# A change to a kernel

A Trainium2 kernel in raw Bass. Each change is traced through the code before it is run; then its result is given, and at the end why.

## The inputs

From the reference program:

~~~python
kernel_name = 'mk_metaformer_d2_conv_nchw256_r4_7bec02'
~~~

The reference program's inputs, by name, type and shape:

~~~text
x: float32 [16, 64, 16, 16]
L0_conv_w_qkv: float32 [768, 64]
L0_conv_w_out: float32 [64, 256]
L0_conv_b_out: float32 [64]
L0_ffn_W_gat: float32 [64, 16]
L0_ffn_att_src: float32 [4, 4]
L0_ffn_att_dst: float32 [4, 4]
L0_ffn_b_gat: float32 [16]
L0_ffn_ln_gamma: float32 [16]
L0_ffn_ln_beta: float32 [16]
L0_ffn_W1: float32 [4, 64, 128]
L0_ffn_b1: float32 [4, 128]
L0_ffn_W2: float32 [4, 128, 64]
L0_ffn_b2: float32 [4, 64]
L0_ffn_edge_index: int32 [2, 262144]
L1_conv_W_qkv: float32 [384, 64]
L1_conv_W_out: float32 [64, 128]
L1_conv_b_out: float32 [64]
L1_conv_g_norm: float32 [64]
L1_conv_g_out: float32 [64]
L1_ffn_Wg: float32 [64, 8]
L1_ffn_bg: float32 [8]
L1_ffn_W1: float32 [8, 64, 256]
L1_ffn_b1: float32 [8, 256]
L1_ffn_W2: float32 [8, 256, 64]
L1_ffn_b2: float32 [8, 64]
~~~

## The kernel

This version passes the check below. Parts that the changes do not touch are left out, as marked.

~~~python
import math
from contextlib import ExitStack
import concourse.bass as bass
from concourse import mybir
F32 = mybir.dt.float32
BF16 = mybir.dt.bfloat16
F16 = mybir.dt.float16
FP8 = mybir.dt.float8e4
I32 = mybir.dt.int32
ALU = mybir.AluOpType
ACT = mybir.ActivationFunctionType
X = mybir.AxisListType.X
RMAX = bass.bass_isa.ReduceOp.max
P = 128
B, C, HW = 16, 64, 256
NODES = B * HW
NT = NODES // P
QT = 8
NQ = NT // QT
QB = 4
HEADS, NE0 = 4, 4
F0 = HEADS * NE0
# ... lines 23 to 32 left out
EB = 8
NBLK = GC // EB
RB = 6
# ... lines 36 to 46 left out
FV = F0 + HEADS
FS = HEADS + F0
# ... lines 49 to 51 left out
HEAD_DIM = 32
LN_C_EPS, LN_T_EPS, LN_EPS, RMS_EPS = 1e-6, 1e-5, 1e-5, 1e-12
# ... lines 54 to 57 left out
def crossing(f):
    lo, hi = 0.0, 4.0 * GC
    for _ in range(60):
# ... lines 61 to 83 left out
def metaformer(nc, ins, table_s, table_d, out):
    (x, w_qkv0, w_out0, b_out0, W_gat, att_src, att_dst, b_gat, ln_gamma, ln_beta, W1_0, b1_0, W2_0, b2_0,
     edges, w_qkv1, w_out1, b_out1, g_norm, g_out, Wg, bg, W1_1, b1_1, W2_1, b2_1) = ins
    with ExitStack() as ctx:
        def sb(name, shape, dt=F32):
            return ctx.enter_context(nc.sbuf_tensor(name, shape, dt))
        sems = {}
        def sem(name):
            if name not in sems:
                sems[name] = ctx.enter_context(nc.semaphore(name))
            return sems[name]
# ... lines 95 to 97 left out
        zeros = sb("zeros", [P, 512], BF16)
        ones = sb("ones", [3, P], BF16)
        b2row = sb("b2row", [3, (NE0 + 1) * C])
        b2bias = sb("b2bias", [3, (NE0 + 1) * C], BF16)
        iota_i = sb("iota_i", [P, P], I32)
        iota = sb("iota", [P, P])
        ones_i = sb("ones_i", [P, 1], I32)
        cnt = sb("cnt", [P, LO])
        digit_row = sb("digit_row", [P, 2, C])
        iota_v = sb("iota_v", [P, NV], F16)
        row_i = sb("row_i", [P, 1], I32)
# ... lines 109 to 115 stand in the diff
        wo0 = sb("wo0", [C, 256])
        wo1 = sb("wo1", [C, P])
        b1r0 = sb("b1r0", [NE0, P])
        b1r1 = sb("b1r1", [NE1 * NH1, P])
        wkvT0 = sb("wkvT0", [C, 512])
        wqkvT1 = sb("wqkvT1", [C, 384])
        cols = sb("cols", [P, 3 * C + NE0 + NE1 * NH1])
        woT0 = cols[:, 0:2 * C].rearrange("p (g c) -> p g c", g=2)
        woT1 = cols[:, 2 * C:3 * C].rearrange("p (g c) -> p g c", g=1)
        b1c0 = cols[:, 3 * C:3 * C + NE0]
        b1c1 = cols[:, 3 * C + NE0:]
        wgat = sb("wgat", [C, FS + HEADS])
        attr = sb("attr", [C, 2, F0])
        attm = sb("attm", [C, 2, F0])
# ... lines 130 to 138 left out
        bo1 = sb("bo1", [P, C])
        go1 = sb("go1", [P, C])
        gn1 = sb("gn1", [C, 1])
        gat_rows = sb("gat_rows", [P, 3, F0])
        xt = sb("xt", [P, NT, C])
        xn = sb("xn", [P, NT, C])
        sq = sb("sq", [P, NT, C])
        num = sb("num", [P, 2, NT, FV])
        red = sb("red", [P, 8, NT])
# ... lines 148 to 154 left out
        oute = sb("oute", [P, NT, NE0, C])
# ... lines 156 to 158 left out
        ekt = big[:, 2048:4096].rearrange("p (a t n) -> p a t n", a=2, t=QT)
# ... lines 160 to 166 left out
        planes = code_words.bitcast(I32).rearrange("p (d n h w) -> p d n h w", d=2, h=2, w=8)
# ... lines 168 to 170 left out
        pairs = sq[:, :, :].rearrange("p t c -> p (t c)")[:, 0:2 * P].rearrange("p (k n) -> p k n", k=2)
# ... lines 172 to 174 left out
        words = wide[:, NT * NE0 * C - 4 * HC:].bitcast(I32).rearrange("p (k n) -> p k n", k=4)
# ... lines 176 to 181 left out
        dst_all = sb("dst_all", [P, EC], I32)
# ... lines 183 to 185 left out
        ebi = big[:, 8192:12288].bitcast(I32).rearrange("p (a n) -> p a n", a=2)
        live, key2 = wide[:, 2 * EC:3 * EC], wide[:, 3 * EC:]
        dec = sb("dec", [P, 2, GC])
        deci = sb("deci", [P, 3, GC], I32)
        idx = sb("idx", [P, 2, GC], I32)
# ... lines 191 to 198 left out
        stage = sb("stage", [P, RB, 2, EB], I32)
        flagf = sb("flagf", [P, 2])
        flagi = sb("flagi", [P, 1], I32)
        tab_s = sb("tab_s", [P, NT, FS])
        tab_d = sb("tab_d", [P, NT, FD])
# ... lines 204 to 221 left out
        msg = sb("msg", [P, 2 * EB * FM], BF16)
        st = msg[:, :].rearrange("p (a j u f) -> p a j u f", a=2, j=EB, u=2)
        bounds = msg[:, 0:4 * GC].bitcast(I32).rearrange("p (a c) -> p a c", a=2)
        pick = msg[0:3 * NE1, 0:NE1 * P].rearrange("p (e n) -> p e n", e=NE1)
        gparts = msg[:, NE1 * P:NE1 * P + NT * 3 * NE1].rearrange("p (t a e) -> p t a e", t=NT, a=3)
        nod = sb("nod", [P, 6, NT, HEADS])
        dres = nod[:, 5, :, :].rearrange("p (t u) h -> p t u h", u=2)
        sc = iota_v[:, :].bitcast(F32).rearrange("p (k t e) -> p k t e", k=4, t=NT)
        rows_d = nc.dram_tensor("rows_dram", (GC, P), BF16, kind="Internal").ap()
        deal_d = nc.dram_tensor("deal_dram", ((CC + 1) * 2 * P,), F32, kind="Internal").ap()
        hid0 = xn[:, 0:XT0 * NE0 // C, :].rearrange("p t c -> p (t c)").rearrange("p (e n) -> p e n", e=NE0)
        block = ctx.enter_context(nc.Block())
        def hidden_bank(m):
            return PS[:, (0, 1, 2, 7)[m % 4], :]
        def gates_turned(k):
            return PS[0:3 * NE1, 6, :].bitcast(BF16)
        def gates_of(n):
            return gT.rearrange("k (p i h j) -> k p h i j", p=4, i=4, h=2)[:, n // 2, n % 2, :, :]
        def queries(u):
# ... lines 241 to 248 stand in the diff
            return 2 * NQ if L == "c1" else 0
        def ffn0_half(n):
            s = n + 3
            return (s // 2, s % 2) if s < 2 * G0 else (None, None)
        def tokens_chunk(m):
            p, e, j, h = m // (2 * NE1 * NH1), m % (2 * NE1 * NH1) // (2 * NH1), m % (2 * NH1) // 2, m % 2
            return 2 * p + h, NH1 * e + j
        def bc(ap, axis, n):
            a = ap.unsqueeze(axis)
            shape = list(a.shape)
            shape[axis] = n
            return a.broadcast_to(shape)
# ... lines 261 to 274 left out
        def _(sp):
# ... lines 276 to 280 left out
            for dst, src in (
# ... lines 282 to 287 left out
            ):
                sp.dma_start(dst, src).then_inc(sem("conv_weights_in"), 16)
                n += 1
            assert n == 8
            for dst, src in (
# ... lines 293 to 300 left out
            ):
                sp.dma_start(dst, src).then_inc(sem("ffn0_weights_in"), 16)
                n += 1
            assert n == 17
            for dst, src in (
                (b2x3[0:NE1, :], b2_1), (b2x3[NE1:2 * NE1, :], b2_1), (b2x3[2 * NE1:, :], b2_1),
                (wg[0:C, :], Wg), (wg[C:P, :], Wg), (bgb[:, :], row(bg)),
                (bo1[:, :], row(b_out1)), (go1[:, :], row(g_out)),
                (gn1[:, :], g_norm.unsqueeze(1)),
            ):
                sp.dma_start(dst, src).then_inc(sem("layer1_weights_in"), 16)
# ... lines 312 to 348 left out
            sp.wait_ge(sem("sums_read"), 1)
# ... lines 350 to 362 left out
        def _(pool):
            nc.gpsimd.memset(ident[:, :], 0.0).then_inc(sem("const0"), 1)
            nc.gpsimd.iota(iota_i[:, :], [[1, P]], base=0, channel_multiplier=0).then_inc(sem("const0"), 1)
            nc.gpsimd.iota(row_i[:, :], [[1, 1]], base=0, channel_multiplier=1).then_inc(sem("const0"), 1)
            nc.gpsimd.iota(keys[:, 0:NV].bitcast(I32), [[1, NV]], base=0, channel_multiplier=0).then_inc(sem("const0"), 1)
            for n, ends in enumerate(EDGES):
                for k in range(2):
                    nc.gpsimd.iota(bounds[:, k, EB * n:EB * (n + 1)], [[-PER, EB]], base=ends[k],
                                   channel_multiplier=0).then_inc(sem("bounds_made"), 1)
            nc.gpsimd.memset(fold[:, :], 0.0).then_inc(sem("fold_steps"), 1)
            nc.gpsimd.memset(digit_row[:, :, :], 0.0).then_inc(sem("digit_rows"), 1)
            nc.gpsimd.memset(ones_i[:, :], 1).then_inc(sem("digit_rows"), 1)
# ... lines 375 to 381 stand in the diff
            pool.wait_ge(sem("digit_rows"), 2)
            at_digit = digit_row[:, :, :].rearrange("p a (h j w) -> p a h j w", h=2, j=4)
            nc.gpsimd.affine_select(out=at_digit, in_=at_digit, compare_op=ALU.not_equal, fill=1.0, base=0,
                                    pattern=[[-64, 2], [-32, 2], [-1, 4], [-4, 8]], channel_multiplier=1)\
                .then_inc(sem("digit_rows"), 1)
            for k in range(NPART):
                pool.wait_ge(sem("fold_steps"), k + 1)
                nc.gpsimd.affine_select(out=fold[:, :], in_=fold[:, :], compare_op=ALU.not_equal, fill=1.0,
                                        base=-FV * k, pattern=[[-NPART * FV, 2], [-1, FV]], channel_multiplier=1)\
                    .then_inc(sem("fold_steps"), 1)
            def split_weights():
                ws = [0]
                def split_step(ins):
                    ws[0] += 1
                    ins.then_inc(sem("split_steps"), 1)
                    pool.wait_ge(sem("split_steps"), ws[0])
                def split(src, n, parts, r0, r1):
                    split_step(nc.gpsimd.tensor_copy(parts[0], src))
                    split_step(nc.gpsimd.tensor_tensor(r0, src, parts[0], ALU.subtract))
                    split_step(nc.gpsimd.tensor_copy(parts[1], r0))
                    split_step(nc.gpsimd.tensor_tensor(r1, r0, parts[1], ALU.subtract))
                    split_step(nc.gpsimd.tensor_copy(parts[2], r1))
                pool.wait_ge(sem("layer1_weights_in"), 144)
# ... lines 405 to 424 stand in the diff
            for n in range(NBLK):
                if EB * n in (SLABS[0][0], SLABS[1][0]):
                    pool.wait_ge(sem("decoded"), 1 if n == 0 else 2)
                if n >= RB:
                    pool.wait_ge(sem("rows_used"), n - RB + 1)
                for j in range(EB):
                    c = EB * n + j
                    nc.gpsimd.indirect_dma_start(
                        gs[:, n % RB, j, :], None, table_s,
                        bass.IndirectOffsetOnAxis(idx_s[:, c:c + 1], axis=0)).then_inc(sem(f"rows_in{n % RB}"), 16)
# ... lines 435 to 439 left out
            with nc.gpsimd.If(left > 0):
                with nc.gpsimd.Fori(0, REST) as g:
                    pool.wait_ge(sem("decoded"), g + 3)
                    nc.gpsimd.sem_inc(sem("staging_seen"), 1)
                    with nc.gpsimd.Fori(0, NBLK // RB) as t:
                        for a in range(RB):
                            i = g * NBLK + t * RB + a
                            pool.wait_ge(sem("rows_used"), i + (NBLK - RB + 1))
                            nc.gpsimd.tensor_copy(stage[:, a, :, :], idx[:, :, bass.ds(t * (RB * EB) + a * EB, EB)])\
                                .then_inc(sem("staged"), 1)
                            pool.wait_ge(sem("staged"), i + 1)
                            nc.gpsimd.sem_inc(sem("staging_seen"), 1)
                            for j in range(EB):
                                nc.gpsimd.indirect_dma_start(
                                    gs[:, a, j, :], None, table_s,
                                    bass.IndirectOffsetOnAxis(stage[:, a, 0, j:j + 1], axis=0))\
                                    .then_inc(sem(f"rows_in{a}"), 16)
                                nc.gpsimd.indirect_dma_start(
# ... lines 458 to 488 stand in the diff
            nc.scalar.copy(cols[:, 0:3 * C], PS[:, 6, 0:3 * C]).then_inc(sem("weights_made"), 1)
            nc.scalar.copy(cols[:, 3 * C:], PS[:, 6, 3 * C:3 * C + NE0 + NE1 * NH1]).then_inc(sem("weights_made"), 1)
            def channel_major(stage, scale=None):
                for k in range(8):
                    act.wait_ge(sem("cm_turned"), chunks_before(stage) + k + 1)
                    src = PS[0:C, 6 + k % 2, :]
                    dst = xc[:, 512 * k:512 * (k + 1)]
                    if scale is None:
                        ins = nc.scalar.copy(dst, src)
                    else:
                        ins = nc.scalar.activation(dst, src, ACT.Copy, scale=scale)
                    ins.then_inc(sem("cm_xc"), 1)
            def pixel_softmax(L, G, yscale=1.0):
                N = NQ * G
                for u in range(N + 1):
# ... lines 504 to 510 left out
                    if u < N:
# ... lines 512 to 515 left out
                        for b in range(QB):
                            bank = 2 * (u % 2) + b // 2
                            nc.scalar.activation(ek[:, u % 2, HW * b:HW * (b + 1)],
                                                 PS[:, bank, HW * (b % 2):HW * (b % 2 + 1)],
                                                 ACT.Exp, bias=nmx[:, u, b:b + 1],
                                                 accum_out=ksum[:, g, QB * q + b:QB * q + b + 1])\
                                .then_inc(sem("att_kexp"), 1)
                    if u >= 1:
                        q, g = v // G, v % G
                        act.wait_ge(sem("att_ymade"), units_before(L) + v + 1)
                        nc.scalar.activation(Ys[L == "c1"][:, g, QB * q:QB * (q + 1), :],
                                             PS[0:C, 6, :].rearrange("p (b n) -> p b n", n=P), ACT.Copy, scale=yscale)\
                            .then_inc(sem("att_yv"), 1)
            channel_major("ln0")
            pixel_softmax("c0", 2)
            act.wait_ge(sem("keys_turned"), 1)
            for k, (a, b) in enumerate(KT):
                nc.scalar.copy(dealt[0:b - a, k, :].rearrange("p (a n) -> p a n", a=2),
                               bc(PS[0:b - a, 5, P * k:P * (k + 1)], 1, 2)).then_inc(sem("keys_copied"), 1)
            for h in range(2):
                act.wait_ge(sem("c0_mmade"), h + 1)
                nc.scalar.copy(MT[:, 8 * h:8 * (h + 1), :], PS[0:C, 6 + h, :].rearrange("p (b n) -> p b n", n=C))\
                    .then_inc(sem("c0_mt"), 1)
            act.wait_ge(sem("keys_turned"), 2)
            nc.scalar.copy(mixed, PS[:, 5, 0:CC]).then_inc(sem("keys_copied"), 1)
            def row_copy(k):
                a, b = SLABS[k]
# ... lines 543 to 549 stand in the diff
            scores = [PS[:, k, 0:16 * W24].rearrange("p (t f) -> p t f", f=W24) for k in range(2)]
            for k in range(2):
                nc.scalar.copy(tab_s[:, 16 * k:16 * (k + 1), :], scores[k][:, :, 0:FS]).then_inc(sem("tab_s_made"), 1)
            for k in range(2):
                nc.scalar.copy(tab_d[:, 16 * k:16 * (k + 1), 0:HEADS], scores[k][:, :, FS:W24])\
                    .then_inc(sem("tab_d_made"), 1)
            def edge_exps(i, b):
                act.wait_ge(sem("edge_scores"), i + 1)
                act.wait_ge(sem("const0"), 4)
                nc.scalar.activation(val[:, b, :, F0:FV], es[:, 2, :, :], ACT.Exp).then_inc(sem("edge_exps"), 1)
            def hidden_gelu0(k):
# ... lines 561 to 567 left out
            def count_copy(k, dst, src):
                act.wait_ge(sem("counts"), k + 1)
                nc.scalar.copy(dst, src).then_inc(sem("counts_copied"), 1)
# ... lines 571 to 592 left out
                    act.wait_ge(sem("node_scores"), k + 1)
                    nc.scalar.activation(nod[:, 2 + k, :, :], nod[:, k, :, :], ACT.Exp).then_inc(sem("node_exps"), 1)
                ffn0_of(*ffn0_half(n))
            act.wait_ge(sem("flag_made"), 1)
            left = nc.scalar.value_load(flagi[0:1, 0:1], min_val=0, max_val=1)
            with nc.scalar.If(left > 0):
                with nc.scalar.Fori(0, REST) as g:
                    with nc.scalar.Fori(0, NBLK // RB) as t:
                        for a in range(RB):
                            edge_exps(g * NBLK + t * RB + (NBLK + a), a % 2)
            act.wait_ge(sem("sums_made"), 1)
# ... lines 604 to 610 stand in the diff
                    act.wait_ge(sem("q_shifted"), u + 1)
                    nc.scalar.activation(qe(u), qe(u), ACT.Exp).then_inc(sem("q_exp"), 1)
                if u >= 1:
# ... lines 614 to 621 stand in the diff
            def hidden_gelu(m):
                act.wait_ge(sem("h1_made"), m + 1)
                if m >= RING:
                    act.wait_ge(sem("h1_used"), (m - RING) // 4 * 4 + 4)
                n, k = tokens_chunk(m)
                nc.scalar.activation(rings[m % RING], hidden_bank(m), ACT.Gelu,
                                     bias=b1c1[:, k:k + 1]).then_inc(sem("h1_gelu"), 1)
            for m in range(RING):
                hidden_gelu(m)
                if m == 1:
                    act.wait_ge(sem("gate_in1"), 1)
# ... lines 633 to 642 left out
        def _(pe):
# ... lines 644 to 646 left out
            for q in range(NQ):
                if q >= 2:
                    pe.wait_ge(sem("xt_made"), q - 1)
                for i in range(QT):
                    t = QT * q + i
# ... lines 652 to 666 left out
            def channel_major(stage, first):
                for k in range(8):
                    pe.wait_ge(sem(f"{stage}_xn"), k // 2 + 1)
                    if k >= 2:
                        pe.wait_ge(sem("cm_xc"), chunks_before(stage) + k - 1)
                    elif k == 0:
                        first()
                    for i in range(4):
                        ins = tr(PS[0:C, 6 + k % 2, P * i:P * (i + 1)], xn[:, 4 * k + i, :], ident[:, :])
                    ins.then_inc(sem("cm_turned"), 1)
            def keys_of(L, G, wk, stage, u):
                q, g = u // G, u % G
                pe.wait_ge(sem("cm_xc"), chunks_before(stage) + 2 * q + 2)
# ... lines 680 to 685 left out
            def context_of(L, G, u):
# ... lines 687 to 690 left out
                for i in range(QT):
# ... lines 692 to 697 left out
                for b in range(QB):
                    for s in range(2):
                        ins = mm(PS[0:C, 6, P * b:P * (b + 1)], xn[:, QT * q + 2 * b + s, :], ekt[:, u % 2, 2 * b + s, :],
                                 start=(s == 0), stop=(s == 1))
                ins.then_inc(sem("att_ymade"), 1)
            def attention(L, G, wk, wv, wo, stage, after=lambda u: None):
                N = NQ * G
                for u in range(N + 3):
                    if u < N:
                        keys_of(L, G, wk, stage, u)
# ... lines 708 to 725 left out
                    after(u)
            def after_weights():
                pe.wait_ge(sem("weights_made"), 4)
            channel_major("ln0", after_weights)
# ... lines 730 to 735 left out
            attention("c0", 2, lambda g: wkvT0[:, P * g:P * (g + 1)], lambda g: wkvT0[:, 256 + P * g:256 + P * (g + 1)],
                      woT0, "ln0", after=keys_dealt)
# ... lines 738 to 751 left out
            for q in range(NQ):
                mm(PS[:, q, :].rearrange("p (t c) -> p t c", c=C), ones[:, :], bc(b2bias[:, NE0 * C:], 1, QT),
                   start=True, stop=False, skip_group_check=True)
                for i in range(QT):
                    t = QT * q + i
# ... lines 757 to 765 left out
            channel_major("ln1", lambda: None)
            pe.wait_ge(sem("cm_xc"), chunks_before("ln1") + 8)
            pe.wait_ge(sem("wgat_made"), 2)
            W24 = FS + HEADS
            for t in range(NT):
# ... lines 771 to 788 left out
                pe.wait_ge(sem("const0"), 4)
# ... lines 790 to 885 left out
            ins.then_inc(sem("sums_made"), 1)
# ... lines 887 to 893 left out
            pe.wait_ge(sem("sums_read"), 1)
            for q in range(NQ):
                pe.wait_ge(sem("oute_gated"), q + 1)
                for e in range(NE0):
                    ins = mm(PS[:, q, :].rearrange("p (t c) -> p t c", c=C), ident[:, :],
                             oute[:, QT * q:QT * (q + 1), e, :], start=(e == 0), stop=(e == NE0 - 1))
                ins.then_inc(sem("oute_summed"), 1)
            channel_major("ln2", lambda: None)
            for u in range(8 + 2):
                if u < 8:
                    pe.wait_ge(sem("cm_xc"), chunks_before("ln2") + u + 1)
# ... lines 905 to 921 left out
            def output1(q):
                pe.wait_ge(sem("att_t"), units_before("c1") + q + 1)
                pe.wait_ge(sem("att_kexp"), QB * units_before("c1") + QB * NQ)
                for i in range(QT):
                    t = QT * q + i
                    ins = mm(PS[:, q, C * i:C * (i + 1)], qc[:, P * t:P * (t + 1)], T[:, 0, t // 2, :], start=True, stop=True)
                ins.then_inc(sem("c1_out"), 1)
            attention("c1", 1, lambda g: wqkvT1[:, P:2 * P], lambda g: wqkvT1[:, 2 * P:3 * P], woT1, "ln2",
                      after=lambda u: output1(u - NQ) if u >= NQ else None)
            output1(NQ - 1)
            for q in range(NQ):
                pe.wait_ge(sem("ln4_xn"), q + 1)
                for i in range(4):
                    t = QT * q + 2 * i
                    ins = tr(PS[:, 2 + q, P * i:P * (i + 1)], xn[:, t:t + 2, :].rearrange("p a c -> p (a c)"), ident[:, :])
# ... lines 937 to 939 left out
            for t in range(NT):
                r, i = slice(C * (t % 2), C * (t % 2 + 1)), t // 2
                ins = mm(PS[:, 3 + t % 2, NE1 * i:NE1 * (i + 1)], xq[r, P * i:P * (i + 1)], wg[r, :], start=True, stop=True)
            ins.then_inc(sem("logits_made"), 1)
            def hidden1(m):
# ... lines 945 to 947 left out
                r = slice(C * (n % 2), C * (n % 2 + 1))
# ... lines 949 to 957 left out
            def pair_bias(p):
# ... lines 959 to 961 left out
                for i in range(4):
                    for h in range(2):
                        mm(PS[C * h:C * (h + 1), 5 + p % 2, P * i:P * (i + 1)], xt[:, QT * p + 2 * i + h, :], ident[:, :],
# ... lines 965 to 1006 left out
        def _(dve):
            V = nc.vector
            steps = [0]
            def then(ins):
                steps[0] += 1
                ins.then_inc(sem("dve_steps"), 1)
                dve.wait_ge(sem("dve_steps"), steps[0])
            for g in range(4):
                s = slice(32 * g, 32 * g + 32)
# ... lines 1016 to 1019 left out
            dve.wait_ge(sem("const0"), 4)
            then(V.tensor_copy(iota[:, :], iota_i[:, :]))
            then(V.tensor_copy(row_id[:, :], row_i[:, :]))
            then(V.tensor_copy(iota_v[:, :], keys[:, 0:NV].bitcast(I32)))
# ... lines 1024 to 1060 left out
            def keep_spans(a, b):
# ... lines 1062 to 1066 left out
                V.tensor_tensor(far[:, a:b], s, keys[:, a:b], ALU.subtract).then_inc(sem("far_made"), 1)
            def decode(k0, a, b):
# ... lines 1069 to 1071 left out
                yield V.tensor_scalar(ki, k0, -1.0, 0.0, ALU.add, ALU.max)
                yield V.tensor_scalar(w, ki, P - 1, 5, ALU.bitwise_and, ALU.logical_shift_left)
                yield V.tensor_scalar(u, ki, 7, NT - 1, ALU.logical_shift_right, ALU.bitwise_and)
# ... lines 1075 to 1077 left out
                yield V.scalar_tensor_tensor(out=k, in0=w, scalar=1.0, in1=kept, op0=ALU.add, op1=ALU.mult)
                yield V.tensor_scalar(vcode[:, a:b], k, -1.0, None, ALU.add)
                yield V.tensor_copy(side[:, a:b, 1], u)
                yield V.tensor_scalar(side[:, a:b, 0], u, 0.5, None, ALU.is_lt)
                yield V.scalar_tensor_tensor(out=idx_d[:, a:b], in0=u, scalar=float(NV), in1=w, op0=ALU.mult, op1=ALU.add)
            DECODE_STEPS = 12
            def rows_of(a, b):
                ki, w, u = deci[:, 0, a:b], deci[:, 1, a:b], deci[:, 2, a:b]
                then(V.tensor_scalar(w, w, P - 1, None, ALU.bitwise_and))
                V.tensor_copy(rowb[:, a:b], w).then_inc(sem("rows_ready"), 1)
                then(V.tensor_scalar(ki, ki, 20, None, ALU.logical_shift_right))
                then(V.scalar_tensor_tensor(out=tcode[:, a:b], in0=ki, scalar=2.0, in1=u, op0=ALU.mult, op1=ALU.add))
            def edges_ready(k):
                a, b = SLABS[k]
                keep_spans(a, b)
                for n, ins in enumerate(decode(keys[:, a:b], a, b)):
                    if n < DECODE_STEPS - 1:
                        then(ins)
# ... lines 1096 to 1121 stand in the diff
            def edge_keys(k):
                if k == 0:
                    V.tensor_scalar(live, src_i, float(NODES - 1) - 0.5, None, ALU.is_lt)
                    then(V.tensor_scalar(key2, dst_i, NV - 0.5, -float((NODES - 1) * NODES), ALU.is_gt, ALU.mult))
                elif k == 1:
                    then(V.scalar_tensor_tensor(out=rows, in0=dst_i, scalar=float(2 * NODES), in1=key2, op0=ALU.mult,
                                                op1=ALU.add))
                elif k == 2:
                    then(V.scalar_tensor_tensor(out=rows, in0=src_i, scalar=1.0, in1=rows, op0=ALU.add, op1=ALU.add))
                elif k == 3:
                    then(V.scalar_tensor_tensor(out=key2, in0=dst_i, scalar=float(NODES) - 0.5, in1=live, op0=ALU.is_lt,
# ... lines 1133 to 1135 left out
                else:
                    then(V.scalar_tensor_tensor(out=dst_all[:, :], in0=live, scalar=float(NODES), in1=dst_i, op0=ALU.mult,
                                                op1=ALU.add))
            for k in range(3):
                edge_keys(k)
            def pixel_attention(L, G, between=lambda u, late: None):
                N = NQ * G
                for u in range(N + 3):
                    if u < N:
                        dve.wait_ge(sem("att_kmade"), units_before(L) + u + 1)
                        V.tensor_reduce(nmx[:, u, :], PS[:, 2 * (u % 2):2 * (u % 2) + 2, :]
                                        .rearrange("p a (b n) -> p (a b) n", n=HW), X, ALU.max,
# ... lines 1148 to 1156 left out
                    if 2 <= u <= N + 1:
# ... lines 1158 to 1160 left out
                        V.tensor_tensor(ctxT[:, g, QB * q:QB * (q + 1), :],
                                        PS[:, 7, :].rearrange("p (b n) -> p b n", n=P), bc(blocks[:, :], 1, QB),
                                        ALU.mult).then_inc(sem("att_ctx"), 1)
                    if u >= 3:
# ... lines 1165 to 1172 left out
                        V.tensor_tensor(T[:, g, QB * q:QB * (q + 1), :],
                                        PS[:, 4, 0:QB * C].rearrange("p (b n) -> p b n", n=C),
                                        bc(r, 2, C), ALU.mult).then_inc(sem("att_t"), 1)
                    between(u, True)
            def expert_bias():
# ... lines 1178 to 1180 left out
                then(V.tensor_tensor(b2rest, b2row[:, :], b2parts[:, 0, :], ALU.subtract))
                then(V.tensor_copy(b2parts[:, 1, :], b2rest))
                then(V.tensor_tensor(b2parts[:, 2, :], b2rest, b2parts[:, 1, :], ALU.subtract))
                then(V.tensor_scalar(b2bias[:, :], b2parts[:, 0, :], ident[0:3, 0:1], None, ALU.mult))
                for k in range(1, 3):
                    ins = V.scalar_tensor_tensor(out=b2bias[:, :], in0=b2parts[:, k, :], scalar=ident[0:3, k:k + 1],
                                                 in1=b2bias[:, :], op0=ALU.mult, op1=ALU.add)
# ... lines 1188 to 1190 left out
            def attention_columns():
                dve.wait_ge(sem("ffn0_weights_in"), 144)
                then(V.tensor_tensor(attm[:, :, :], attr[:, :, :], bc(wgat[:, HEADS:FS], 1, 2), ALU.mult))
                for k, c in ((0, 0), (1, FS)):
                    V.tensor_reduce(wgat[:, c:c + HEADS], attm[:, k, :].rearrange("p (h e) -> p h e", e=NE0), X, ALU.add)\
# ... lines 1196 to 1217 left out
                    expert_bias() if late else compact(14)
                elif u == 10 and late:
                    edge_keys(5)
                    attention_columns()
            pixel_attention("c0", 2, between0)
            dve.wait_ge(sem("keys_copied"), 3)
            sort_live(0, SLABS[0][1])
            dve.wait_ge(sem("bounds_made"), 2 * NBLK)
            then(V.tensor_scalar(bounds[:, :, :], bounds[:, :, :], float(2 * NODES), None, ALU.mult))
            edges_ready(0)
            def add_attention(q):
# ... lines 1229 to 1235 stand in the diff
                .then_inc(sem("score_max"), 1)
            dve.wait_ge(sem("tab_d_made"), 2)
            d_own = tab_d[:, :, 0:HEADS].rearrange("p (u t) h -> p t u h", u=2)
            then(V.tensor_copy(dparts[:, 0, :, :, :], d_own))
            then(V.tensor_tensor(dres[:, :, :, :], d_own, dparts[:, 0, :, :, :], ALU.subtract))
            then(V.tensor_copy(dparts[:, 1, :, :, :], dres[:, :, :, :]))
            V.tensor_tensor(dparts[:, 2, :, :, :], dres[:, :, :, :], dparts[:, 1, :, :, :], ALU.subtract)\
                .then_inc(sem("dparts_made"), 1)
            def row_hot(n):
                r = n % RH
                dve.wait_ge(sem(f"rows_back{r}"), 16 * (n // RH + 1))
                V.tensor_scalar(hiT[r], hiT[r], row_id[:, 0:1], None, ALU.is_equal).then_inc(sem("row_hot"), 1)
            def d_side(n):
# ... lines 1249 to 1251 left out
                then(V.tensor_tensor(tmask[:, :, 0:nt], bc(tcode[:, c0:c0 + EB], 2, nt), bc(iota[:, 2 * t0:2 * t1], 1, EB),
# ... lines 1253 to 1256 left out
                V.tensor_tensor(picked, got.rearrange("p c (t h) -> p c t h", h=HEADS), bc(tmask[:, :, 0:nt], 3, HEADS),
                                ALU.mult).then_inc(sem("d_taken"), 1)
                dve.wait_ge(sem("d_taken"), n + 1)
                then(V.tensor_reduce(dval[:, b, :, :], picked.rearrange("p c t h -> p c h t"), X, ALU.add))
                then(V.tensor_tensor(dguard[:, b, 1, :, :], dval[:, b, :, :], bc(gmax[:, 1, :], 1, EB), ALU.add))
                then(V.scalar_tensor_tensor(out=dguard[:, b, 0, :, :], in0=dguard[:, b, 1, :, :], scalar=SLOPE,
                                            in1=dguard[:, b, 1, :, :], op0=ALU.mult, op1=ALU.max))
            def scores(r, ad, guard, done):
                e1, e2, e3 = (es[:, k, :, :] for k in range(3))
                done(V.tensor_tensor(e1, gs[:, r, :, 0:HEADS], ad, ALU.add))
                done(V.scalar_tensor_tensor(out=e2, in0=e1, scalar=SLOPE, in1=e1, op0=ALU.mult, op1=ALU.max))
                V.tensor_tensor(e3, e2, guard, ALU.subtract).then_inc(sem("edge_scores"), 1)
            def messages(i, r, b, sides, done):
                dve.wait_ge(sem("edge_exps"), i + 1)
                v = val[:, b, :, :]
                V.tensor_tensor(v[:, :, 0:F0].rearrange("p j (h e) -> p j h e", e=NE0),
                                gs[:, r, :, HEADS:FS].rearrange("p j (h e) -> p j h e", e=NE0),
                                bc(v[:, :, F0:FV], 3, NE0), ALU.mult).then_inc(sem("rows_used"), 1)
                dve.wait_ge(sem("rows_used"), i + 1)
                done(V.tensor_copy(vparts[:, :, 0, :], v))
                done(V.tensor_tensor(vrest[:, :, :], v, vparts[:, :, 0, :], ALU.subtract))
                done(V.tensor_copy(vparts[:, :, 1, :], vrest[:, :, :]))
                done(V.tensor_tensor(vparts[:, :, 2, :], vrest[:, :, :], vparts[:, :, 1, :], ALU.subtract))
                V.tensor_tensor(st[:, b, :, :, :], bc(vparts[:, :, :, :].rearrange("p j k f -> p j (k f)"), 2, 2),
                                bc(sides, 3, NPART * FV), ALU.mult).then_inc(sem("st_made"), 1)
# ... lines 1282 to 1302 left out
            def node_scores(k):
                if k:
                    dve.wait_ge(sem("last_in"), 16)
                a = tab_s[:, :, 0:HEADS] if k == 0 else bc(last[:, 0:HEADS], 1, NT)
# ... lines 1307 to 1320 left out
            then(V.tensor_tensor(nod[:, 4, :, :], tab_d[:, :, 0:HEADS], bc(gmax[:, 1, :], 1, NT), ALU.add))
# ... lines 1322 to 1325 left out
            for n in range(NBLK):
# ... lines 1327 to 1344 left out
                if n == NHC:
                    dve.wait_ge(sem("far_made"), 2)
                    V.tensor_reduce(flagf[:, 0:1], keys[:, GC:2 * GC + CC + EC], X, ALU.max).then_inc(sem("rest_max"), 1)
# ... lines 1348 to 1383 left out
            dve.wait_ge(sem("sums_made"), 1)
            V.tensor_copy(acc_s[:, NV // 2:], PS[0:FM, 2:4, :].rearrange("p a n -> p (a n)")).then_inc(sem("acc_v"), 1)
            dve.wait_ge(sem("counts_copied"), 3)
            then(V.scalar_tensor_tensor(out=nod[:, 3, :, :], in0=nod[:, 3, :, :], scalar=0.25, in1=bc(cnt[:, :], 2, HEADS),
# ... lines 1388 to 1395 left out
            ins.then_inc(sem("sums_read"), 1)
            dve.wait_ge(sem("sums_read"), 1)
            then(V.tensor_tensor(by_head(num[:, 1, :, 0:F0]), by_head(h_self), bc(nod[:, 2, :, :], 3, NE0), ALU.mult))
            then(V.tensor_tensor(num[:, 0, :, 0:F0], num[:, 0, :, 0:F0], num[:, 1, :, 0:F0], ALU.add))
            then(V.tensor_tensor(by_head(num[:, 1, :, 0:F0]), by_head(bc(h_last, 1, NT)), bc(nod[:, 3, :, :], 3, NE0),
                                 ALU.mult))
            then(V.tensor_tensor(num[:, 0, :, 0:F0], num[:, 0, :, 0:F0], num[:, 1, :, 0:F0], ALU.add))
            then(V.tensor_tensor(num[:, 0, :, F0:FV], num[:, 0, :, F0:FV], nod[:, 2, :, :], ALU.add))
            then(V.scalar_tensor_tensor(out=num[:, 0, :, F0:FV], in0=num[:, 0, :, F0:FV], scalar=1e-16,
                                        in1=nod[:, 3, :, :], op0=ALU.add, op1=ALU.add))
            then(V.reciprocal(nod[:, 4, :, :], num[:, 0, :, F0:FV]))
            then(V.tensor_tensor(by_head(num[:, 0, :, 0:F0]), by_head(num[:, 0, :, 0:F0]), bc(nod[:, 4, :, :], 3, NE0),
                                 ALU.mult))
            agg = num[:, 0, :, 0:F0]
            tmp = num[:, 1, :, 0:F0]
            then(V.tensor_tensor(agg, agg, bc(gat_rows[:, 0, :], 1, NT), ALU.add))
            then(V.tensor_reduce(red[:, 0, :], agg, X, ALU.add))
            then(V.tensor_scalar(red[:, 1, :], red[:, 0, :], -1.0 / F0, None, ALU.mult))
# ... lines 1414 to 1421 stand in the diff
            then(V.tensor_reduce(sc[:, 0, :, 0:NE0], agg.rearrange("p t (h e) -> p t e h", e=NE0), X, ALU.add))
            then(V.tensor_scalar(sc[:, 0, :, 0:NE0], sc[:, 0, :, 0:NE0], 1.0 / HEADS, None, ALU.mult))
            def gates(n, N, tmp, parts=False):
                s = sc[:, 0, :, 0:N]
                over = tmp.rearrange("p (t e j) -> p t e j", e=N, j=N)
                for j in range(N):
                    sj = s[:, :, j:j + 1]
                    ins = V.tensor_tensor(over[:, :, 0:j + 1, j], sj.broadcast_to([P, NT, j + 1]), s[:, :, 0:j + 1],
                                          ALU.is_gt)
                    if j + 1 < N:
                        ins = V.tensor_tensor(over[:, :, j + 1:, j], sj.broadcast_to([P, NT, N - 1 - j]),
                                              s[:, :, j + 1:], ALU.is_ge)
                then(ins)
                then(V.tensor_reduce(sc[:, 3, :, 0:N], over, X, ALU.add))
                then(V.tensor_reduce(red[:, 4, :], s, X, ALU.max))
                V.tensor_tensor(sc[:, 1, :, 0:N], s, bc(red[:, 4, :], 2, N), ALU.subtract).then_inc(sem(f"gate_in{n}"), 1)
# ... lines 1438 to 1440 left out
                then(V.tensor_reduce(red[:, 5, :], sc[:, 2, :, 0:N], X, ALU.add))
                then(V.reciprocal(red[:, 6, :], red[:, 5, :]))
                g = sc[:, 3, :, 0:N]
                then(V.tensor_tensor(g, sc[:, 2, :, 0:N], bc(red[:, 6, :], 2, N), ALU.mult))
                if parts:
                    then(V.tensor_copy(gparts[:, :, 0, :], g))
                    then(V.tensor_tensor(sc[:, 1, :, :], g, gparts[:, :, 0, :], ALU.subtract))
                    then(V.tensor_copy(gparts[:, :, 1, :], sc[:, 1, :, :]))
                    V.tensor_tensor(gparts[:, :, 2, :], sc[:, 1, :, :], gparts[:, :, 1, :], ALU.subtract)\
                        .then_inc(sem("gates1"), 1)
            gate_tmp = num[:, :, :, :].rearrange("p a t f -> p (a t f)")
            gates(0, NE0, gate_tmp[:, 0:512])
            dve.wait_ge(sem("oute_made"), NT)
            for q in range(NQ):
                T8 = slice(QT * q, QT * (q + 1))
                V.tensor_tensor(oute[:, T8, :, :], oute[:, T8, :, :], bc(sc[:, 3, T8, 0:NE0], 3, C), ALU.mult)\
                    .then_inc(sem("oute_gated"), 1)
            def add_experts(q):
                T8 = slice(QT * q, QT * (q + 1))
                dve.wait_ge(sem("oute_summed"), q + 1)
                then(V.tensor_tensor(xt[:, T8, :], xt[:, T8, :], PS[:, q, :].rearrange("p (t c) -> p t c", c=C), ALU.add))
# ... lines 1462 to 1468 stand in the diff
                    if u >= 4:
                        dve.wait_ge(sem("q_turned"), u - 3)
                    src = queries(u).rearrange("p (k d) -> p k d", d=HEAD_DIM)
                    top = red[:, 4, 16 * (u % 2):16 * (u % 2) + 16]
                    then(V.tensor_reduce(top, src, X, ALU.max))
                    V.tensor_tensor(qe(u), src, bc(top, 2, HEAD_DIM), ALU.subtract).then_inc(sem("q_shifted"), 1)
                if u >= 1:
                    dve.wait_ge(sem("q_exp"), u)
                    then(V.tensor_reduce(red[:, 5, 0:16], qe(u - 1), X, ALU.add))
                    then(V.reciprocal(red[:, 6, 0:16], red[:, 5, 0:16]))
                    V.tensor_tensor(qe(u - 1), qe(u - 1), bc(red[:, 6, 0:16], 2, HEAD_DIM), ALU.mult)\
                        .then_inc(sem("q_soft"), 1)
            pixel_attention("c1", 1)
            for q in range(NQ):
# ... lines 1483 to 1496 stand in the diff
                ins = V.tensor_tensor(by_parity[:, h, :, :],
                                      PS[:, 3 + h, 0:NE1 * NT // 2].rearrange("p (i e) -> p i e", e=NE1),
                                      bc(bgb[:, :], 1, NT // 2), ALU.add)
                if h == 0:
                    then(ins)
            then(ins)
            gates(1, NE1, sq[:, :, :].rearrange("p t c -> p (t c)"), parts=True)
            def last_sum(p):
                dve.wait_ge(sem("h1_used"), 4 * NE1 * (p + 1))
                V.tensor_copy(ob[:, 512 * p:512 * (p + 1)], PS[:, 5 + p % 2, :]).then_inc(sem("y_made"), 1)
            for m in range(8 * NE1 * NH1):
# ... lines 1508 to 1514 left out
def leaky_steps(V, dst, tmp, a, b, guard):
    return (lambda: V.tensor_tensor(tmp, a, b, ALU.add),
            lambda: V.scalar_tensor_tensor(out=tmp, in0=tmp, scalar=SLOPE, in1=tmp, op0=ALU.mult, op1=ALU.max),
            lambda: V.tensor_tensor(dst, tmp, guard, ALU.subtract))
# ... lines 1519 to 1538 left out
~~~

## The check

Each version is built for the chip and then run in the instruction-level simulator with its race detector on. The run must end, and the outputs must be finite and agree with the reference within bounds. A version can fail by a data race, a semaphore race, a deadlock, NaN or inf, wrong values, a read of memory that it has not written, or a refusal by the build. The simulator fills memory that was never written with NaN and refuses most reads of bytes that still belong to an earlier tile.

## Change 1, to the kernel above

~~~diff
--- before.py
+++ after.py
@@ -109,7 +109,7 @@
         row_id = sb("row_id", [P, 1])
         fold = sb("fold", [FM, FU])
         blocks = sb("blocks", [P, P])
-        mhalf = sb("mhalf", [P, NT])
+        bst = sb("bst", [P, NT, 6])
         wkv0 = sb("wkv0", [P, 4, C])
         wq0 = sb("wq0", [P, 2, C])
         wqkv1 = sb("wqkv1", [P, 3, C])
@@ -241,8 +241,6 @@
             return PS[:, (0, 1, 4)[u % 3], :]
         def qe(u):
             return big[:, 4096 + 512 * (u % 4):4096 + 512 * (u % 4 + 1)].rearrange("p (k d) -> p k d", d=HEAD_DIM)
-        def rounds_before(stage):
-            return NQ * ("ln0", "ln1", "ln2", "ln3r", "ln4").index(stage)
         def chunks_before(stage):
             return 8 * ("ln0", "ln1", "ln2").index(stage)
         def units_before(L):
@@ -375,7 +373,6 @@
             nc.gpsimd.memset(zeros[:, :], 0.0).then_inc(sem("zeros_made"), 1)
             nc.gpsimd.memset(ones[:, :], 1.0).then_inc(sem("ones_made"), 1)
             nc.gpsimd.memset(keys[:, 2 * GC + CC + EC:], 0.0).then_inc(sem("pad_made"), 1)
-            nc.gpsimd.memset(mhalf[:, :], -0.5).then_inc(sem("zeros_made"), 1)
             pool.wait_ge(sem("const0"), 4)
             nc.gpsimd.affine_select(out=ident[:, :], in_=ident[:, :], compare_op=ALU.not_equal, fill=1.0, base=0,
                                     pattern=[[-1, P]], channel_multiplier=1).then_inc(sem("ident_made"), 1)
@@ -405,20 +402,6 @@
                 n3 = 3 * NE1
                 split(b2x3[:, :], C, [b2s[:, k, :] for k in range(3)], rsc[0:n3, 0, 0:C], rsc[0:n3, 1, 0:C])
                 nc.gpsimd.memset(rsc[:, 0, 0:1], 0.0).then_inc(sem("weights_split"), 1)
-            ps = [0]
-            def pool_step(ins):
-                ps[0] += 1
-                ins.then_inc(sem("pool_steps"), 1)
-                pool.wait_ge(sem("pool_steps"), ps[0])
-            def inverse_roots(stage, scale, eps):
-                for q in range(NQ):
-                    pool.wait_ge(sem("ln_sq"), rounds_before(stage) + q + 1)
-                    ss, var, r = (red[:, k, QT * q:QT * (q + 1)] for k in (0, 2, 3))
-                    pool_step(nc.gpsimd.tensor_scalar(var, ss, scale, eps, ALU.mult, ALU.add))
-                    nc.gpsimd.tensor_tensor(r, var, mhalf[:, 0:QT], ALU.pow).then_inc(sem("ln_rstd"), 1)
-            pool.wait_ge(sem("zeros_made"), 2)
-            inverse_roots("ln0", 1.0 / C, LN_C_EPS)
-            inverse_roots("ln1", 1.0 / C, LN_T_EPS)
             pool.wait_ge(sem("score_max"), 1)
             nc.gpsimd.partition_all_reduce(gmax[:, 1, :], gmax[:, 0, :], P, RMAX).then_inc(sem("score_all"), 1)
             pool.wait_ge(sem("table_s_out"), 16)
@@ -458,31 +441,19 @@
                                     gd[:, a, j, :], None, table_d,
                                     bass.IndirectOffsetOnAxis(stage[:, a, 1, j:j + 1], axis=0))\
                                     .then_inc(sem(f"rows_in{a}"), 16)
-            pool.wait_ge(sem("gat_var"), 1)
-            nc.gpsimd.tensor_tensor(red[:, 3, :], red[:, 2, :], mhalf[:, :], ALU.pow).then_inc(sem("gat_rstd"), 1)
             nc.gpsimd.memset(pick[:, :, :], 0.0).then_inc(sem("pick_steps"), 1)
             for k in range(3):
                 pool.wait_ge(sem("pick_steps"), k + 1)
                 nc.gpsimd.affine_select(out=pick[:, :, :], in_=pick[:, :, :], compare_op=ALU.not_equal, fill=1.0,
                                         base=-NE1 * k, pattern=[[-1, NE1], [0, P]], channel_multiplier=1)\
                     .then_inc(sem("pick_steps"), 1)
-            inverse_roots("ln2", 1.0 + RMS_EPS / C, RMS_EPS * LN_C_EPS)
             split_weights()
-            inverse_roots("ln3r", 1.0, RMS_EPS)
-            inverse_roots("ln4", 1.0 / C, LN_T_EPS)
         @block.scalar
         def _(act):
             for q in range(NQ):
                 act.wait_ge(sem("xt_turned"), q + 1)
                 nc.scalar.copy(xt[:, QT * q:QT * (q + 1), :],
                                PS[:, q % 2, :].rearrange("p (t c) -> p t c", c=C)).then_inc(sem("xt_made"), 1)
-            def squares(stage):
-                for q in range(NQ):
-                    act.wait_ge(sem("ln_centred"), rounds_before(stage) + q + 1)
-                    for t in range(QT * q, QT * (q + 1)):
-                        ins = nc.scalar.activation(sq[:, t, :], xn[:, t, :], ACT.Square, accum_out=red[:, 0, t:t + 1])
-                    ins.then_inc(sem("ln_sq"), 1)
-            squares("ln0")
             act.wait_ge(sem("weights_turned"), 3)
             nc.scalar.copy(wkvT0[:, :], PS[0:C, 4, :]).then_inc(sem("weights_made"), 1)
             nc.scalar.copy(wqkvT1[:, :], PS[0:C, 5, 0:384]).then_inc(sem("weights_made"), 1)
@@ -543,7 +514,6 @@
                 act.wait_ge(sem("row_turned"), k + 1)
                 nc.scalar.copy(rowT[0:b - a, k, :], row_turned(k)).then_inc(sem("row_copied"), 1)
             row_copy(0)
-            squares("ln1")
             channel_major("ln1")
             act.wait_ge(sem("tables_turned"), 1)
             W24 = FS + HEADS
@@ -604,7 +574,6 @@
             nc.scalar.copy(acc_s[:, 0:NV // 2], PS[0:FM, 0:2, :].rearrange("p a n -> p (a n)")).then_inc(sem("acc_a"), 1)
             act.wait_ge(sem("gate_in0"), 1)
             nc.scalar.activation(sc[:, 2, :, 0:NE0], sc[:, 1, :, 0:NE0], ACT.Exp).then_inc(sem("gate_exp0"), 1)
-            squares("ln2")
             channel_major("ln2", gn1[:, 0:1])
             for u in range(8 + 1):
                 if u < 8:
@@ -614,8 +583,10 @@
                     act.wait_ge(sem("q_turned"), u)
                     nc.scalar.copy(qc[:, 512 * (u - 1):512 * u], PS[:, 2 + (u - 1) % 2, :]).then_inc(sem("qc_made"), 1)
             pixel_softmax("c1", 1, gn1[:, 0:1])
-            squares("ln3r")
-            squares("ln4")
+            for q in range(NQ):
+                T8 = slice(QT * q, QT * (q + 1))
+                act.wait_ge(sem("z_made"), q + 1)
+                nc.scalar.activation(sq[:, T8, :], xn[:, T8, :], ACT.Square).then_inc(sem("z_squared"), 1)
             for q in range(NQ):
                 act.wait_ge(sem("xq_turned"), q + 1)
                 nc.scalar.copy(xq[:, 512 * q:512 * (q + 1)], PS[:, 2 + q, :]).then_inc(sem("xq_made"), 1)
@@ -1096,26 +1067,34 @@
                 ins.then_inc(sem("decoded"), 1)
                 dve.wait_ge(sem("decoded"), k + 1)
                 rows_of(a, b)
-            def sums(q, src, stage):
-                T8 = slice(QT * q, QT * (q + 1))
-                then(V.tensor_reduce(red[:, 0, T8], src[:, T8, :], X, ALU.add))
-                then(V.tensor_scalar(red[:, 1, T8], red[:, 0, T8], -1.0 / C, None, ALU.mult))
-                V.tensor_tensor(xn[:, T8, :], src[:, T8, :], bc(red[:, 1, T8], 2, C), ALU.add)\
-                    .then_inc(sem("ln_centred"), 1)
-            def scaled(q, stage, signal):
-                T8 = slice(QT * q, QT * (q + 1))
-                dve.wait_ge(sem("ln_rstd"), rounds_before(stage) + q + 1)
-                V.tensor_tensor(xn[:, T8, :], xn[:, T8, :], bc(red[:, 3, T8], 2, C), ALU.mult)\
-                    .then_inc(sem(signal), 1)
-            def layer_norm(stage, ready, after=None):
+            def inverse_root(v, r, h, t):
+                then(V.tensor_scalar(h, v, -0.5, None, ALU.mult))
+                then(V.tensor_scalar(r.bitcast(I32), v.bitcast(I32), -0.5, float(0x5f3759df), ALU.mult, ALU.add))
+                for _ in range(3):
+                    then(V.tensor_tensor(t, r, r, ALU.mult))
+                    then(V.tensor_tensor(t, t, h, ALU.mult))
+                    then(V.scalar_tensor_tensor(out=r, in0=t, scalar=1.5, in1=r, op0=ALU.add, op1=ALU.mult))
+            def layer_norm(stage, ready, scale, eps):
                 for q in range(NQ):
                     ready(q)
-                    sums(q, xt, stage)
+                    for t in range(QT * q, QT * (q + 1)):
+                        ins = V.bn_stats(bst[:, t, :], xt[:, t, :])
+                then(ins)
+                odd, mean, var, r, h, tmp = (red[:, k, :] for k in range(6))
+                V.tensor_tensor(mean, bst[:, :, 1], bst[:, :, 4], ALU.add)
+                V.tensor_tensor(var, bst[:, :, 2], bst[:, :, 5], ALU.add)
+                then(V.tensor_tensor(odd, bst[:, :, 1], bst[:, :, 4], ALU.subtract))
+                then(V.scalar_tensor_tensor(out=odd, in0=odd, scalar=C / 4.0, in1=odd, op0=ALU.mult, op1=ALU.mult))
+                V.tensor_scalar(mean, mean, 0.5, None, ALU.mult)
+                then(V.tensor_tensor(var, var, odd, ALU.add))
+                then(V.tensor_scalar(var, var, scale, eps, ALU.mult, ALU.add))
+                inverse_root(var, r, h, tmp)
                 for q in range(NQ):
-                    scaled(q, stage, f"{stage}_xn")
-                    if after:
-                        after(q)
-            layer_norm("ln0", lambda q: dve.wait_ge(sem("xt_made"), q + 1))
+                    for t in range(QT * q, QT * (q + 1)):
+                        ins = V.tensor_scalar(xn[:, t, :], xt[:, t, :], mean[:, t:t + 1], r[:, t:t + 1], ALU.subtract,
+                                              ALU.mult)
+                    ins.then_inc(sem(f"{stage}_xn"), 1)
+            layer_norm("ln0", lambda q: dve.wait_ge(sem("xt_made"), q + 1), 1.0 / C, LN_C_EPS)
             dve.wait_ge(sem("edges_in"), 16)
             src_i, dst_i = ebi[:, 0, :], ebi[:, 1, :]
             fold_hi = sq[:, :, :].rearrange("p t c -> p (t c)")[:, 0:EC // 2]
@@ -1229,7 +1208,7 @@
                 dve.wait_ge(sem("c0_out"), q + 1)
                 T8 = slice(QT * q, QT * (q + 1))
                 then(V.tensor_tensor(xt[:, T8, :], xt[:, T8, :], PS[:, q, :].rearrange("p (t c) -> p t c", c=C), ALU.add))
-            layer_norm("ln1", add_attention)
+            layer_norm("ln1", add_attention, 1.0 / C, LN_T_EPS)
             sort_live(SLABS[1][0], GC)
             dve.wait_ge(sem("tab_s_made"), 2)
             V.tensor_reduce(gmax[:, 0, :], tab_s[:, :, 0:HEADS].rearrange("p t h -> p h t"), X, ALU.max)\
@@ -1414,8 +1393,8 @@
             then(V.tensor_tensor(agg, agg, bc(red[:, 1, :], 2, F0), ALU.add))
             then(V.tensor_tensor(tmp, agg, agg, ALU.mult))
             then(V.tensor_reduce(red[:, 0, :], tmp, X, ALU.add))
-            V.tensor_scalar(red[:, 2, :], red[:, 0, :], 1.0 / F0, LN_EPS, ALU.mult, ALU.add).then_inc(sem("gat_var"), 1)
-            dve.wait_ge(sem("gat_rstd"), 1)
+            then(V.tensor_scalar(red[:, 2, :], red[:, 0, :], 1.0 / F0, LN_EPS, ALU.mult, ALU.add))
+            inverse_root(red[:, 2, :], red[:, 3, :], red[:, 4, :], red[:, 5, :])
             then(V.tensor_tensor(agg, agg, bc(red[:, 3, :], 2, F0), ALU.mult))
             then(V.tensor_tensor(agg, agg, bc(gat_rows[:, 1, :], 1, NT), ALU.mult))
             then(V.tensor_tensor(agg, agg, bc(gat_rows[:, 2, :], 1, NT), ALU.add))
@@ -1462,7 +1441,7 @@
             dve.wait_ge(sem("layer1_weights_in"), 144)
             then(V.tensor_scalar(gn1[:, :], gn1[:, :], float(C) ** 0.5, None, ALU.mult))
             then(V.tensor_scalar(go1[:, :], go1[:, :], float(C) ** 0.5, None, ALU.mult))
-            layer_norm("ln2", add_experts)
+            layer_norm("ln2", add_experts, 1.0 + RMS_EPS / C, RMS_EPS * LN_C_EPS)
             for u in range(8 + 1):
                 if u < 8:
                     dve.wait_ge(sem("q_made"), u + 1)
@@ -1483,14 +1462,22 @@
                 dve.wait_ge(sem("c1_out"), q + 1)
                 T8 = slice(QT * q, QT * (q + 1))
                 V.tensor_tensor(xn[:, T8, :], PS[:, q, :].rearrange("p (t c) -> p t c", c=C),
-                                bc(bo1[:, :], 1, QT), ALU.add).then_inc(sem("ln_centred"), 1)
+                                bc(bo1[:, :], 1, QT), ALU.add).then_inc(sem("z_made"), 1)
+            for q in range(NQ):
+                T8 = slice(QT * q, QT * (q + 1))
+                dve.wait_ge(sem("z_squared"), q + 1)
+                ins = V.tensor_reduce(red[:, 2, T8], sq[:, T8, :], X, ALU.add)
+            then(ins)
+            then(V.tensor_scalar(red[:, 2, :], red[:, 2, :], RMS_EPS, None, ALU.add))
+            inverse_root(red[:, 2, :], red[:, 7, :], red[:, 4, :], red[:, 5, :])
             def add_attention1(q):
-                scaled(q, "ln3r", "z_scaled")
-                dve.wait_ge(sem("z_scaled"), q + 1)
                 T8 = slice(QT * q, QT * (q + 1))
-                then(V.tensor_tensor(sq[:, T8, :], xn[:, T8, :], bc(go1[:, :], 1, QT), ALU.mult))
+                for t in range(QT * q, QT * (q + 1)):
+                    ins = V.scalar_tensor_tensor(out=sq[:, t, :], in0=xn[:, t, :], scalar=red[:, 7, t:t + 1], in1=go1[:, :],
+                                                 op0=ALU.mult, op1=ALU.mult)
+                then(ins)
                 then(V.tensor_tensor(xt[:, T8, :], xt[:, T8, :], sq[:, T8, :], ALU.add))
-            layer_norm("ln4", add_attention1)
+            layer_norm("ln4", add_attention1, 1.0 / C, LN_T_EPS)
             dve.wait_ge(sem("logits_made"), 1)
             by_parity = sc[:, 0, :, :].rearrange("p (i h) e -> p h i e", h=2)
             for h in range(2):
~~~

### Trace

1. Diff in order.
 - Buffers: `mhalf` goes; `bst` [P, NT, 6] F32 comes (768 bytes a partition for 128).
 - Helpers: `rounds_before` goes.
 - Pool start: the `mhalf` memset and its `zeros_made` increment go.
 - Pool middle: `pool_step`, `inverse_roots`, the wait `zeros_made` 2 and the ln0/ln1 roots go.
 - Pool end: the wait on `gat_var`, the `pow` and the ln2/ln3r/ln4 roots go; the `pick` memset and selects and `split_weights()` stay.
 - ACT: all `squares` go; a loop on `z_made` writes `sq` and increments `z_squared`.
 - DVE: `sums`, `scaled` and the old `layer_norm` become `bn_stats` with `inverse_root` over `red` rows 0 to 5.
 - DVE later: the GAT norm uses `inverse_root`; `z_made`, `z_squared` and `red` row 7 serve the RMS norm; five `layer_norm` calls gain scale and eps.

2. `bst`. Who writes it before the read? For each t, `V.bn_stats(bst[:, t, :], xt[:, t, :])` fills six fields; t runs 0..7, then 8..15, up to 31, and `then(ins)` waits on the last. Reads are fields 1, 2, 4 and 5 of all 32 tiles. The earlier DVE results are covered by an in-order queue, since ScalarE and VectorE queues are strict FIFO as the Trainium skill's PSUM page says, and the wait is on the last of them. Space grows by 640 bytes.

3. Norm arithmetic. Two halves of 32 elements combine as M2a + M2b + d²·32·32/64 = M2a + M2b + 16d². The code has `scalar=C / 4.0` = 16, multiplied by odd twice. `mean` is the half sum. The variance is then scaled by 1/64 plus eps, which matches the old ss·scale + eps. This fits fields 2 and 5 being count times variance; the Trainium skill does not say the field layout, but C/4 is consistent only with that.

4. Is `mean` ordered? `V.tensor_tensor(mean, ...)` and the `var` sum carry no wait, but the following `then(odd)` waits on a later instruction of the same queue. `V.tensor_scalar(mean, mean, 0.5, ...)` is followed by `then(var + odd)`. Both close before the read of `mean[:, t:t + 1]` in the normalising loop.

5. `inverse_root`. The bit trick computes bits·(−0.5) + 0x5f3759df on int32 views. The Vector ALU is fp32 and exact only below 2^24, so near 2^30 the seed is off by at most some tens to hundreds of units in the last place, negligible against the 3.4 percent seed error. Three steps r ← r(1.5 − 0.5vr²) take the error to about 2e-3, 5e-6, then fp32 rounding. Every step goes through `then`. Values close here.

6. RMS section. `z_made` reaches 1..4 as DVE writes `xn` for q = 0..3; ACT waits q + 1 and squares into `sq`; DVE waits `z_squared` q + 1 and reduces into `red[:, 2]`. `red[:, 7]` holds the root while ln4 uses rows 0 to 5, so row 7 survives q = 0..3 of `add_attention1`. That function rewrites `sq` after all four `z_squared` waits, and ln4 writes `xn` only after them. No cycle: ACT's loop follows `pixel_softmax("c1")`, just as `squares("ln3r")` did.

7. `zeros_made` now ends at 1. The printed wait for 2 is removed with the second increment.

8. Removed Pool waits. What did `pool.wait_ge(sem("gat_var"), 1)` order besides the `pow`? The next line is `nc.gpsimd.memset(pick[:, :, :], 0.0)`, and `pick = msg[0:3 * NE1, 0:NE1 * P]`. The same bytes carry `st = msg[:, :].rearrange("p (a j u f) -> p a j u f", a=2, ...)`, the message operand: DVE writes `st[:, b, ...]` and increments `st_made`, for PE to consume. `bounds` is there as well. `pick` begins at column 0, partition 0, so it falls in the a = 0 half of `st`.

9. The old order: DVE waits `sums_made` 1, which PE increments after the accumulation, then computes the GAT numerator and increments `gat_var`; Pool waited for it. So the memset followed every write and PE read of `st`.

10. The new order on Pool. In the main loop, n = 0..5 have no `rows_used` wait; n = 6 waits 1; the last, n = NBLK − 1, waits NBLK − RB = NBLK − 6. `rows_used` is incremented before the block's `st` is written, so blocks NBLK−6 to NBLK−1 are not covered by that wait. Then comes the `left` branch. Its setup lines are left out; ACT's counterpart waits `flag_made`. Could that close it? Any wait there stands ahead of Pool's rest-edge loop, which supplies rows that PE's sums may still need, so waiting there for `sums_made` would block the left > 0 case. `flag_made` follows a maximum over keys begun at n == NHC; it is a DVE event and does not cover PE's last reads.

11. With left = 0 Pool goes straight to the `pick` memset. With left > 0 its last iteration waits `rows_used` only up to i + NBLK − RB + 1, with i the rest index, again six blocks short. Block NBLK−2 (NBLK is a multiple of 6, so b = 0) lies exactly in the a = 0 half. DVE's write of it and PE's read of it have no path to the Pool memset on the printed lines. The independent-engine warning of the Trainium skill's architecture page applies: nothing orders two engines but a semaphore.

12. The selects behind the memset wait only on `pick_steps`, Pool's own count. `split_weights()` also loses its place behind ln2, waiting only `layer1_weights_in` 144; the aliasing of `rsc` is in left-out lines, so nothing is drawn from it.

13. Ranking. The norm arithmetic, `red` sharing and `z_made`/`z_squared` hold. The Pool memset and selects on `msg` lack any order against PE's reads of the last blocks' `st`. A race detector should see this on any schedule; on an early schedule, zeros also land in live messages, but the unordered access comes first. The forecast is a data race on `msg`.

Verdict before the run: it fails with a data race (chance of passing: 6 in 100).

### Result

The version failed with a data race.

~~~text
RaceCondition: Single-core race (core 0)
WRITE(msg) without proper synchronization with prior op READ(msg) which is PE instruction #2232, but this WRITE is only synchronized with PE instructions through #2231.
Prior Instruction I-4535 :  PE Matmult wait:S[const0]>=4 out=[dt.float32@PS_set:[[4096, 120], [1, 226]]] in=[dt.bfloat16@big_set:[[25600, 128], [1, 226]], dt.bfloat16@msg_set:[[1920, 128], [1, 120]]] start_tensor_calc=False stop_tensor_calc=False tile_size=(128, 128) tile_position=(0, 0) 
Current Instruction I-1078 :  PL Memset out=[dt.bfloat16@msg_set:[[1920, 24], [1, 1024]]] mode=Const constant=0  update:S[pick_steps]++1
~~~

## Trying a fix

Step 8 names the removed wait on `gat_var`; step 13 forecasts the race. Pool `Memset` I-1078 on `msg_set` is synchronised only through PE #2231, while matmul #2232 (I-4535) reads it. `sums_read` restores the order. As step 12 notes, `split_weights()` also lost its place, so it waits for `ln2_xn`.

~~~diff
--- before.py
+++ after.py
@@ -442,4 +442,5 @@
                                     bass.IndirectOffsetOnAxis(stage[:, a, 1, j:j + 1], axis=0))\
                                     .then_inc(sem(f"rows_in{a}"), 16)
+            pool.wait_ge(sem("sums_read"), 1)
             nc.gpsimd.memset(pick[:, :, :], 0.0).then_inc(sem("pick_steps"), 1)
             for k in range(3):
@@ -448,4 +449,5 @@
                                         base=-NE1 * k, pattern=[[-1, NE1], [0, P]], channel_multiplier=1)\
                     .then_inc(sem("pick_steps"), 1)
+            pool.wait_ge(sem("ln2_xn"), NQ)
             split_weights()
         @block.scalar
~~~

DVE raises `sums_read` after its wait on `sums_made`, which follows PE's message matmuls, so the memset comes after every `st` write and read. `ln2_xn` reaches NQ once per run and stands behind the expert sums and `gate_exp0`, as the old ln2 roots did. Neither signal needs the Pool work held back, so no cycle is expected. The remaining risk is a second fault, in left-out lines or the new norm arithmetic, that the race hid. Chance of passing: 86 in 100.

The patched version passed the check.

The pass confirms that the reported race is cured: the `sums_read` wait puts the memset behind PE's message reads. The `ln2_xn` wait adds order that this race does not need and keeps `split_weights()` behind ln2, as before the change; no run tested it alone. The forecast's `gate_exp0` claim rests on a left-out wait. PE's message matmuls are in left-out lines too; that they all stand before `sums_made` is borne out by the pass. The patched version was not run on a chip. No other printed place needs mending.

## Why change 1 failed

The Trainium skill's architecture page gives the rule: engines run independently, and only semaphores order them. `pick` and `st` share the bytes of `msg`. Before the change, DVE raised `gat_var` only after its own wait on `sums_made`, so Pool's wait kept the memset behind PE's reads. A chip would be exposed too: an early memset puts zeros into live messages (not run).

The trace in hindsight. Steps 8 to 11 decided it: the lost `gat_var` wait, the alias with `st`, and PE's last reads having no path to the Pool memset.

Step 8 is false where it says `pick` "falls in the a = 0 half of `st`". The message gives 1920 columns, so each half has 960; `pick` covers 1024, on its 24 partitions the whole a = 0 half and 64 columns of a = 1. The race stands.

Step 1 miscounts: the diff has four `layer_norm` calls, ln0, ln1, ln2 and ln4, not five. Step 3's scale of 1/64 does not hold for ln2, whose scale is `1.0 + RMS_EPS / C`; the match with the old scale and eps stands. Neither slip touches the race.

Step 10's list of uncovered blocks is incomplete: `rows_used` is raised before the same block's `st` is written, so the wait for NBLK − 6 leaves block NBLK−7 uncovered too. The race stands all the same. Step 10 rested partly on left-out `flag_made` lines; step 11 took NBLK as a multiple of 6, and the parity of the main loop's buffer, without their lines. The result settles that no unseen wait closed the gap. The `rsc` doubt of step 12 stays open as to need: in the patched version `split_weights()` stands behind both added waits, `sums_read` and `ln2_xn`.

To carry over. When a change moves work off an engine and deletes its wait, check whether any later instruction there touches bytes, under whatever name, that another engine also accesses, where at least one of the two writes and only that wait had ordered them.
